# A change to a kernel

A Trainium2 kernel in raw Bass. Each change is traced through the code before it is run; then its result is given, and at the end why.

## The inputs

From the reference program:

~~~python
kernel_name = 'mk_gnn_ffn_d2_gnn_r8_6c7230'
~~~

The reference program's inputs, by name, type and shape:

~~~text
x: float32 [3750, 256]
src: int32 [60000]
dst: int32 [60000]
edge_attr_20: float32 [60000, 20]
edge_type_8: int32 [60000]
L0_gnn_conv_weights: float32 [8, 4, 256, 64]
L0_gnn_attn_l: float32 [8, 4, 64]
L0_gnn_attn_r: float32 [8, 4, 64]
L0_gnn_h_bias: float32 [256]
L0_ffn_sW1: float32 [256, 256]
L0_ffn_sb1: float32 [256]
L0_ffn_sW2: float32 [256, 128]
L0_ffn_sb2: float32 [128]
L0_ffn_sW3: float32 [128, 256]
L0_ffn_sb3: float32 [256]
L0_ffn_eW1: float32 [4, 256, 128]
L0_ffn_eb1: float32 [4, 128]
L0_ffn_eW2: float32 [4, 128, 64]
L0_ffn_eb2: float32 [4, 64]
L0_ffn_eW3: float32 [4, 64, 256]
L0_ffn_eb3: float32 [4, 256]
L0_ffn_gW: float32 [256, 4]
L0_ffn_gb: float32 [4]
L1_gnn_Wf1: float32 [20, 256]
L1_gnn_bf1: float32 [256]
L1_gnn_Wf2: float32 [256, 256]
L1_gnn_bf2: float32 [256]
L1_gnn_Wu1: float32 [256, 256]
L1_gnn_bu1: float32 [256]
L1_gnn_Wu2: float32 [256, 256]
L1_gnn_bu2: float32 [256]
L1_gnn_gamma: float32 [256]
L1_gnn_beta: float32 [256]
L1_ffn_gate_w: float32 [256, 16]
L1_ffn_gate_b: float32 [16]
L1_ffn_w1: float32 [16, 256, 512]
L1_ffn_w2: float32 [16, 256, 512]
L1_ffn_w3: float32 [16, 512, 256]
~~~

## The kernel

This version passes the check below. Parts that the changes do not touch are left out, as marked.

~~~python
from contextlib import ExitStack
import concourse.bass as bass
from concourse import mybir
ALU = mybir.AluOpType
ACT = mybir.ActivationFunctionType
AX = mybir.AxisListType
F32 = mybir.dt.float32
BF16 = mybir.dt.bfloat16
U16 = mybir.dt.uint16
I32 = mybir.dt.int32
P = 128
NODES, D = 3750, 256
NT = -(-NODES // P)
TAIL = NODES - (NT - 1) * P
PADN = NT * P
# ... lines 16 to 19 left out
K = 4
ET = 588
TS = ET + -(-EJ // P)
# ... lines 23 to 25 left out
assert 0 < EV <= EJ and (EDGES + NT * (K * P - 1)) // (K * P) <= ET // K and ET % (3 * K) == 0
LATE = 152
COLS0 = 32, 32, 187, EJ - LATE - 251
COLS1 = 71, ET // K - 4, 30, 10, EJ - (ET // K - 4) - 40 - 71 - 59, 59
assert sum(COLS0) + LATE == EJ == sum(COLS1)
RELS, HEADS, HD = 8, 4, 64
FW = D + HEADS
# ... lines 33 to 35 left out
MT = 74
assert (2 * NODES + EX1 * (P - 1)) // P <= MT
RAMP = 640
# ... lines 39 to 44 stand in the diff
    def __enter__(self):
        self.ctx.__enter__()
        return self
# ... lines 48 to 54 left out
    def sb(self, name, shape, dt=F32):
        return self.ctx.enter_context(self.nc.sbuf_tensor(f"{self.name}_{name}", shape, dt))
    def ps(self, name, shape, dt=F32):
        return self.ctx.enter_context(self.nc.psum_tensor(f"{self.name}_{name}", shape, dt))
    def sem(self, name):
        self.sems.append(self.nc.alloc_semaphore(name=f"{self.name}_{name}"))
        return self.sems[-1]
# ... lines 62 to 66 left out
        self.eng, self.sem, self.n = eng, sem, 0
# ... lines 68 to 71 left out
def bcast(ap, dims):
    return bass.AP(ap.tensor, ap.offset, [list(ap.ap[0])] + [list(d) for d in dims])
# ... lines 74 to 77 left out
        self.eng, self.sem, self.start, self.n = eng, sem, start, 0
# ... lines 79 to 84 left out
def wait_positive(eng, sem, n):
    if not isinstance(n, int) or n > 0:
        eng.wait_ge(sem, n)
def keep_apart(eng):
    eng.nop(nofuse=True)
def flat(ap, pattern="p a b -> p (a b)"):
    return ap.rearrange(pattern)
# ... lines 92 to 101 left out
def constants(nc, c, a, x_res, dst, src, typ, dst_loaded, src_loaded):
    with Stage(nc, "const") as s:
        made, dv, edged, placed = s.sem("made"), s.sem("dv"), s.sem("edged"), s.sem("placed")
# ... lines 105 to 113 left out
        def _(pool):
            nc.gpsimd.memset(x_res[:, NT - 1, :], 0.0).then_inc(made, 1)
            nc.gpsimd.iota(ramp_i[:, :], pattern=[[1, RAMP]], base=0, channel_multiplier=0).then_inc(made, 1)
            nc.gpsimd.memset(c["ident"][:, :], 0.0).then_inc(made, 1)
            nc.gpsimd.memset(c["before"][:, :], 1.0).then_inc(made, 1)
            nc.gpsimd.memset(c["upto"][:, :], 1.0).then_inc(made, 1)
            nc.gpsimd.memset(c["beyond"][:, :], 1.0).then_inc(made, 1)
            pool.wait_ge(made, 6)
            nc.gpsimd.affine_select(out=c["ident"][:, :], in_=c["ident"][:, :], compare_op=ALU.not_equal, fill=1.0,
                                    base=0, pattern=[[-1, P]], channel_multiplier=1).then_inc(made, 1)
            nc.gpsimd.affine_select(out=c["before"][:, :], in_=c["before"][:, :], compare_op=ALU.is_gt, fill=0.0,
                                    base=0, pattern=[[1, P]], channel_multiplier=-1).then_inc(made, 1)
            nc.gpsimd.affine_select(out=c["beyond"][:, :], in_=c["beyond"][:, :], compare_op=ALU.is_ge, fill=0.0,
# ... lines 127 to 130 left out
        def _(dve):
            nc.vector.memset(dst[96:P, EV:EJ], PADN).then_inc(edged, 1)
            nc.vector.memset(src[96:P, EV:EJ], PADN).then_inc(edged, 1)
            nc.vector.memset(typ[96:P, EV:EJ], 0).then_inc(edged, 1)
            nc.vector.memset(c["place"][:, :], 0.0).then_inc(placed, 1)
            dve.wait_ge(placed, 1)
            nc.vector.memset(c["place"][:, NT - 1:NT], 1.0).then_inc(dv, 1)
# ... lines 138 to 144 stand in the diff
            nc.vector.tensor_copy(c["beforeb"][:, :], c["before"][:, :]).then_inc(dv, 1)
            for q in range(3):
                nc.vector.tensor_copy(c["thrice"][32 * q:32 * q + 32, :], c["ident"][32 * q:32 * q + 32, 32 * q:32 * q + 32]).then_inc(dv, 1)
def positions(nc, name, c, n_part, n_free, bins, bin_f, pos_f, lane_f, tile_f, tile_bin, group=1, side=None):
# ... lines 149 to 151 left out
    with Stage(nc, name) as s:
# ... lines 153 to 160 left out
        dv, pe_s = s.sem("dv"), s.sem("pe")
# ... lines 162 to 165 left out
        before = c["before"]
# ... lines 167 to 171 left out
        def _(pe):
            pe.wait_ge(counted, 1)
            nc.tensor.matmul(pp[0:bins, 0, 0:1], cnt[q, :], c["ones"][q, 0:1], start=True, stop=True).then_inc(pe_s, 1)
# ... lines 175 to 180 left out
            nc.tensor.matmul(pp[0:1, 3, :], c["ones"][0:bins, 0:1], reached[:, :], start=True, stop=True).then_inc(pe_s, 1)
# ... lines 182 to 243 left out
def layer_norm(nc, name, c, x_res, xnT, table=None, add=False, side=None, fill=None, gate=None, stats=None, between=None, ahead=None):
    SL, BEHIND = 5, 2
    assert NT % SL == 0
    with Stage(nc, name) as s:
# ... lines 248 to 251 left out
        dv, seen, var_ready, std_ready = s.sem("dv"), s.sem("seen"), s.sem("var_ready"), s.sem("std_ready")
        row_ready, turned, copied, added = s.sem("row_ready"), s.sem("turned_done"), s.sem("copied"), s.sem("added")
# ... lines 254 to 264 left out
        def _(dve):
            v = nc.vector
            if stats is None:
                with dve.Fori(0, NT) as t:
                    v.bn_stats(flat(st[:, bass.ds(t, 1), :]), flat(x_res[:, bass.ds(t, 1), :])).then_inc(seen, 1)
# ... lines 270 to 281 left out
            def normalise(t, i, u):
                wait_positive(dve, turned, t - SL + 1)
# ... lines 284 to 288 left out
                v.tensor_scalar(row[u][:, :], x, rstd[:, bass.ds(t, 1)], shift[:, bass.ds(t, 1)], ALU.mult, ALU.add).then_inc(row_ready, 1)
# ... lines 290 to 299 left out
        def _(act):
            act.wait_ge(var_ready, 1)
            nc.scalar.activation(t0[:, :], var[:, :], ACT.Sqrt, bias=c["ln_eps"][:, 0:1]).then_inc(std_ready, 1)
            def keep(t, i, u):
                act.wait_ge(turned, t + 1)
                nc.scalar.activation(xnT[:, :, bass.ds(t * P, P)], pst[u][:, :, :], ACT.Copy).then_inc(copied, 1)
            tiles(act, keep)
        @block.tensor
        def _(pe):
            def turn(t, i, u):
# ... lines 310 to 312 left out
                    ins = nc.tensor.transpose(pst[u][:, h, :], row[u][:, h * P:(h + 1) * P], c["ident"][:, :])
                ins.then_inc(turned, 1)
# ... lines 315 to 359 left out
def rank(nc, name, c, binb, bins, tiles, stride, addr_i, tile_bin, group, busy=None, side=None, keep=None):
    SIZE = group * P
    shift = SIZE.bit_length() - 1
    SLOTS = 4
    with Stage(nc, name) as s:
        mask = s.sb("mask", [P, bins, EJ], BF16)
        total, incl, base, rest = (s.sb(n, [bins, EJ]) for n in ("total", "incl", "base", "rest"))
        middle, parts = s.sb("middle", [bins, EJ], BF16), s.sb("parts", [96, EJ], BF16)
# ... lines 368 to 374 left out
        dv, masked, totalled, rounded, ended = (s.sem(n) for n in ("dv", "masked", "totalled", "rounded", "ended"))
# ... lines 376 to 381 left out
        def _(pe):
# ... lines 383 to 404 left out
            nc.tensor.matmul(ptiles[0:1, :], c["ones"][0:bins, 0:1], reached[:, :], start=True, stop=True).then_inc(counted, 1)
        @block.vector
        def _(dve):
# ... lines 408 to 410 left out
            for b in range(bins):
                v.tensor_scalar(mask[:, b, :], binb.out[:, :], float(b), None, ALU.is_equal).then_inc(masked, 1)
# ... lines 413 to 460 left out
def edge_records(nc, c, a, x_res, dst, src, typ, dst_loaded, src_loaded, rec0, rec1, empty1, addr0, addr1, bins0, bins1, table0, late):
    with Stage(nc, "keys") as k:
        empty0 = k.sb("empty0", [P, ET // TABLE0_PARTS, W0])
# ... lines 464 to 466 left out
        def fill(s):
            cleared, filled, zeroed = s.sem("cleared"), s.sem("filled"), s.sem("zeroed")
            def programs(block):
                @block.gpsimd
                def _(pool):
                    nc.gpsimd.memset(attr[96:P, EV:EJ, :], 0.0).then_inc(zeroed, 1)
                    pool.wait_ge(zeroed, 1)
                    nc.gpsimd.memset(empty0[:, :, :], 0.0).then_inc(cleared, 1)
# ... lines 475 to 481 stand in the diff
                @block.sync
                def _(sp):
                    sp.wait_ge(cleared, 3)
                    rows0 = table0.rearrange("(p t) w -> p t w", p=P)[:, 0:ET, :].rearrange("p (i t) w -> p i t w", i=TABLE0_PARTS)
                    for i in range(TABLE0_PARTS):
                        sp.dma_start(rows0[:, i], empty0[:, :, :]).then_inc(filled, 16)
                    sp.dma_start(x_res[:, 0:NT - 1, :], a["x"][0:(NT - 1) * P, :].rearrange("(t p) d -> p t d", p=P)).then_inc(x_loaded, 16)
                    sp.dma_start(x_res[0:TAIL, NT - 1, :], a["x"][(NT - 1) * P:NODES, :]).then_inc(x_loaded, 16)
# ... lines 490 to 493 left out
        def send(s):
            sender = Sender(nc, s, table0, rec0, addr0, 0, COLS0[0])
            kept = s.sem("attr_kept")
            def programs(block):
# ... lines 498 to 501 left out
                def _(act):
                    act.wait_ge(attr_loaded, 48)
                    nc.scalar.activation(rec1[:, :, 0:NG], attr[:, :, :], ACT.Copy).then_inc(kept, 1)
# ... lines 505 to 534 left out
def place_edges(nc, c, late, placed, stored, side, more):
# ... lines 536 to 538 left out
    with Stage(nc, "place0") as s:
        lane_is = [s.sb(f"lane_is{u}", [P, C, P]) for u in range(2)]
        tile_is = [s.sb(f"tile_is{u}", [P, C, ET]) for u in range(2)]
        whole, part, source, none = s.sb("whole", [P, ET], I32), s.sb("part", [P, ET], I32), s.sb("source", [P, ET]), s.sb("none", [P, ET])
        found = s.ps("found", [P, 1024])
        dv, marked, summed = (s.sem(n) for n in ("dv", "marked", "summed"))
# ... lines 545 to 556 left out
        def _(pe):
            for j in chunks:
                for i in range(C):
                    first, last = j + i == 0, j * C + i == LATE - 1
                    pe.wait_ge(marked, j * (C + 1) + i + 2)
                    for lo, hi in ((0, 512), (512, ET)):
                        ins = nc.tensor.matmul(found[:, lo:hi], lane_is[j % 2][:, i, :], tile_is[j % 2][:, i, lo:hi], start=first, stop=last)
                ins.then_inc(summed, 1)
        @block.vector
        def _(dve):
            v, do = nc.vector, Chain(dve, dv)
            for j in chunks:
                u, cols = j % 2, slice(j * C, (j + 1) * C)
                wait_positive(dve, summed, j - 1)
                v.tensor_tensor(lane_is[u][:, :, :], bcast(c["ramp"][:, 0:P], [[0, C], [1, P]]),
                                late.lane[:, cols].unsqueeze(2).broadcast_to([P, C, P]), ALU.is_equal).then_inc(marked, 1)
                for i in range(C):
                    e = j * C + i
                    v.tensor_scalar(tile_is[u][:, i, :], c["ramp"][:, 0:ET], late.tile[:, e:e + 1], late.value[:, e:e + 1],
# ... lines 576 to 582 stand in the diff
            do(v.tensor_scalar(part[:, :], whole[:, :], 7, None, ALU.bitwise_and))
            do(v.tensor_copy(placed[:, :, 2], part[:, :]))
            do(v.tensor_scalar(whole[:, :], whole[:, :], 3, None, ALU.logical_shift_right))
            do(v.tensor_copy(source[:, :], whole[:, :]))
            do(v.scalar_tensor_tensor(out=source[:, :], in0=placed[:, :, 2], scalar=float(PADN), in1=source[:, :], op0=ALU.mult, op1=ALU.add))
            do(v.tensor_tensor(placed[:, :, 0], source[:, :], none[:, :], ALU.add))
class ProjectionWeights:
    def __init__(self, nc, s, a):
        self.nc, self.a = nc, a
        self.w, self.wr = s.sb("w", [P, 2, RELS, FW]), s.sb("wr", [P, 2, RELS * HEADS])
        self.al, self.ar = s.sb("al", [P, RELS, D]), s.sb("ar", [P, RELS, D])
        self.prod = s.sb("prod", [P, RELS * D])
        self.w_loaded, self.a_loaded, self.made = s.sem("w_loaded"), s.sem("a_loaded"), s.sem("w_made")
    def load(self, sp):
        cw = self.a["L0_gnn_conv_weights"].rearrange("r h (c p) d -> c p r h d", p=P)
        for k in range(2):
            for r in range(RELS):
                sp.dma_start(self.w[:, k, r, 0:D].rearrange("p (h d) -> p h d", h=HEADS), cw[k, :, r]).then_inc(self.w_loaded, 16)
        for t, name in ((self.al, "L0_gnn_attn_l"), (self.ar, "L0_gnn_attn_r")):
            sp.dma_start(flat(t[:, :, :]), rows(self.a[name].rearrange("r h d -> (r h d)"))).then_inc(self.a_loaded, 16)
    STEPS = 8
    def make(self, dve, n):
        v = self.nc.vector
        k, vec, dest = [(0, self.al, self.w[:, 0, :, D:FW]), (0, self.ar, self.wr[:, 0, :].rearrange("p (r h) -> p r h", r=RELS)),
                        (1, self.al, self.w[:, 1, :, D:FW]), (1, self.ar, self.wr[:, 1, :].rearrange("p (r h) -> p r h", r=RELS))][n // 2]
        if n == 0:
            dve.wait_ge(self.w_loaded, 16 * 2 * RELS)
            dve.wait_ge(self.a_loaded, 32)
        wait_positive(dve, self.made, n)
        if n % 2 == 0:
            v.tensor_tensor(self.prod[:, :].rearrange("p (r f) -> p r f", r=RELS), self.w[:, k, :, 0:D], vec[:, :, :], ALU.mult).then_inc(self.made, 1)
        else:
            v.tensor_reduce(dest, self.prod[:, :].rearrange("p (r h d) -> p r h d", r=RELS, h=HEADS), AX.X, ALU.add).then_inc(self.made, 1)
def project(nc, m, xnT, er, feat, out, stored, send_side):
    w, wr = m.w, m.wr
    with Stage(nc, "proj") as s:
        xs = [s.sb(f"xs{u}", [P, 2, P]) for u in range(2)]
        ps = [s.ps(f"ps{r}", [P, 512]) for r in range(7)]
# ... lines 621 to 633 stand in the diff
                    keep_apart(sp)
                    sp.wait_ge(ev_v, (i * 2 + u + 1) * MOVES_V)
                    keep_apart(sp)
                    sp.dma_start(fv[bass.ds(i * 2 + u, 1)].rearrange("a p r f -> (a p) r f"), out[u][:, :, :]).then_inc(stored[u], 16)
# ... lines 638 to 643 stand in the diff
                    wait_positive(dve, stored[u], i * 16)
                    for r in range(ON_ACT, RELS):
                        dve.wait_ge(mm, t * RELS + r + 1)
                        v.tensor_copy(out[u][:, r, :], ps[r % 7][:, 0:FW]).then_inc(ev_v, 1)
                    dve.wait_ge(er_done, t + 1)
                    v.tensor_copy(flat(er[:, bass.ds(t, 1), :]), pe_er[:, 0:RELS * HEADS]).then_inc(ev_v, 1)
# ... lines 650 to 653 left out
        def _(act):
            def take(t, u):
                nc.scalar.activation(xs[u][:, :, :], xnT[:, :, bass.ds(t * P, P)], ACT.Copy).then_inc(xs_ready, 1)
            def tile(t, u, i, last=False):
# ... lines 658 to 661 left out
                for r in range(ON_ACT):
                    act.wait_ge(mm, t * RELS + r + 1)
                    nc.scalar.activation(out[u][:, r, :], ps[r][:, 0:FW], ACT.Copy).then_inc(ev_a, 1)
# ... lines 665 to 673 left out
        def _(pe):
            def tile(t, u, first=False):
                pe.wait_ge(xs_ready, t + 1)
                for r in range(RELS):
                    if r == RELS - 1:
                        pe.wait_ge(ev_a, t * ON_ACT + 1)
                    elif not first and r == 0:
                        pe.wait_ge(ev_v, (t - 1) * MOVES_V + RELS - ON_ACT)
# ... lines 682 to 702 left out
def attend(nc, c, a, er, acc, x_res, rec1, addr1, table0, table1, feat, bins0, placed, more):
    GROUPS, SLOTS, DEPTH = ET // K, 4, 4
# ... lines 705 to 707 left out
    ROWS = 2 * K * HEADS
    four = range(SLOTS)
    with Stage(nc, "att") as s:
        recs = s.sb("recs", [P, ET, W0])
        rowidx = s.sb("rowidx", [P, ET], I32)
        typ = s.sb("typ", [P, ET, RELS], BF16)
# ... lines 714 to 720 stand in the diff
        keep = [s.sb(f"keep{u}", [P, HEADS]) for u in four]
        f = [s.sb(f"f{u}", [P, K, HEADS, H1]) for u in range(2)]
        ert = s.sb("ert", [P, K, HEADS, RELS])
        ers, z = s.sb("ers", [P, K, HEADS]), s.sb("z", [P, K, HEADS])
        tmax, drop = s.sb("tmax", [P, HEADS]), s.sb("drop", [P, HEADS])
        mnew = [s.sb(f"mnew{u}", [P, HEADS]) for u in four]
        binf, fresh, reset = s.sb("binf", [1, GROUPS]), s.sb("fresh", [1, GROUPS]), s.sb("reset", [P, GROUPS])
        mparts = s.sb("mparts", [P, 2, HEADS], BF16)
        erparts = s.sb("erparts", [P, 3, NT, RELS * HEADS], BF16)
        rest = s.sb("rest", [P, NT, RELS * HEADS])
# ... lines 731 to 733 left out
        pmax = s.ps("pmax", [P, K, HEADS, P])
        pT, pE = s.ps("pT", [P, 1024], BF16), s.ps("pE", [ROWS, 1024], BF16)
        terms = s.ps("terms", [P, 2, K, 2 * RELS * HEADS])
        per, pme = terms[:, 0, :, :], terms[:, 1, :, :]
        psum = s.ps("psum", [P, 512])
        bias = s.sb("bias", [P, D])
# ... lines 740 to 746 stand in the diff
        fresh_ready, fresh_spread = s.sem("fresh_ready"), s.sem("fresh_spread")
        me_ready, keep_ready, below_ready, ex_ready = (s.sem(n) for n in ("me_ready", "keep_ready", "below_ready", "ex_ready"))
# ... lines 749 to 751 left out
        def in_steps(eng, step):
# ... lines 753 to 756 left out
            with eng.Fori(2, GROUPS // SLOTS) as i:
                for u in four:
# ... lines 759 to 766 left out
        def _(sp):
            sp.dma_start(recs[:, :, :], table0.rearrange("(p t) w -> p t w", p=P)[:, 0:ET, :]).then_inc(loaded, 16)
            sp.dma_start(bias[:, :], rows(a["L0_gnn_h_bias"])).then_inc(bias_loaded, 16)
            sp.wait_ge(loaded, 16)
        @block.gpsimd
        def _(pool):
# ... lines 773 to 775 left out
            for g in range(GROUPS):
# ... lines 777 to 780 left out
                for k in range(K):
                    nc.gpsimd.indirect_dma_start(
                        out=got[u][:, k, :], out_offset=None, in_=feat,
# ... lines 784 to 789 left out
            for u in four:
# ... lines 791 to 793 left out
        def _(dve):
            v, do = nc.vector, Chain(dve, ready)
            do(v.tensor_copy(erparts[:, 0], er[:, :, :]))
            do(v.tensor_tensor(rest[:, :, :], er[:, :, :], erparts[:, 0], ALU.subtract))
# ... lines 798 to 803 stand in the diff
                v.tensor_reduce(select[:, :], c["ident"][0:ROWS, 0:ROWS].rearrange("r (q k h) -> r k q h", q=2, k=K), AX.XY, ALU.add).then_inc(ready, 1)
            with_bins = Chain(dve, fresh_ready)
            v.memset(fresh[:, 0:1], 1.0)
# ... lines 807 to 809 left out
            v.tensor_tensor(x_res[:, :, :], x_res[:, :, :], bcast(bias[:, :], [[0, NT], [1, D]]), ALU.add).then_inc(ready, 1)
# ... lines 811 to 814 left out
            v.tensor_tensor(recs[:, :, 1:3], recs[:, :, 1:3], placed[:, :, 1:3], ALU.add).then_inc(merged, 1)
            dve.wait_ge(merged, 2)
            v.tensor_tensor(typ[:, :, :], bcast(c["ramp"][:, 0:RELS], [[0, ET], [1, RELS]]),
# ... lines 818 to 824 stand in the diff
                def running_maximum(out, done):
                    v.scalar_tensor_tensor(out=out, in0=mnew[s3][:, :], scalar=reset[:, bass.ds(g2, 1)], in1=tmax[:, :],
                                           op0=ALU.add, op1=ALU.max).then_inc(done, 1)
                if 1 in parts:
                    at = [spread_at(s1, q) for q in range(2)]
                    dve.wait_ge(er_ready, g1 + 1)
                    v.tensor_tensor(ert[:, :, :, :], per[:, :, 0:RELS * HEADS].rearrange("p k (r h) -> p k h r", r=RELS),
# ... lines 832 to 838 stand in the diff
                if 4 in parts:
                    bin4 = bin_of(dve, g4)
                if 1 in parts:
                    dve.wait_ge(picked, g1 + 1)
                    v.tensor_reduce(ers[:, :, :], ert[:, :, :, :], AX.X, ALU.add).then_inc(ers_ready, 1)
                if 3 in parts:
# ... lines 845 to 847 left out
                    v.tensor_tensor(f[(u - 3) % 2][:, 0:n, :, 0:HD], got[s3][:, 0:n, 0:D].rearrange("p k (h d) -> p k h d", h=HEADS),
                                    ex[:, 0:n, :].unsqueeze(3).broadcast_to([P, n, HEADS, HD]), ALU.mult).then_inc(f_ready, 1)
                if 1 in parts:
                    dve.wait_ge(got_s[s1], ((i + 1) if u else i) * 16 * K)
                    dve.wait_ge(ers_ready, g1 + 1)
                    v.tensor_tensor(z[:, :, :], ers[:, :, :], got[s1][:, :, D:FW], ALU.add).then_inc(z_ready, 1)
                if 4 in parts:
                    dve.wait_ge(sum_ready, g4 + 1)
                    dve.wait_ge(shrunk_ready, (g4 + 1) * HEADS)
                    v.tensor_tensor(flat(flat(acc[:, bass.ds(bin4, 1), :, :], "p a b c -> p a (b c)")), flat(shrunk[:, :, :]), psum[:, 0:HEADS * H1], ALU.add).then_inc(acc_done, 1)
                if 1 in parts:
                    dve.wait_ge(z_ready, g1 + 1)
                    v.scalar_tensor_tensor(out=e[s1][:, :, :], in0=z[:, :, :], scalar=SLOPE, in1=z[:, :, :], op0=ALU.mult, op1=ALU.max).then_inc(e_done, 1)
                if 2 in parts:
                    dve.wait_ge(max_ready, g2 + 1)
                    v.tensor_reduce(tmax[:, :], pmax[:, :, :, :].rearrange("p k h e -> p h k e"), AX.XY, ALU.max).then_inc(tmax_ready, 1)
                if 1 in parts:
                    dve.wait_ge(high, g1 + 1)
                    v.tensor_tensor(at[1], e[s1][:, :, :], at[0], ALU.subtract).then_inc(e_ready, 1)
# ... lines 867 to 882 left out
        def _(act):
            nc.scalar.activation(acc[:, :, :, :].rearrange("p t h f -> p t (h f)"), bcast(c["ramp"][:, 0:HEADS * H1], [[0, NT], [1, HEADS * H1]]),
                                 ACT.Copy, scale=0.0).then_inc(zeroed, 1)
            act.wait_ge(zeroed, 1)
            def step(t, i, u, parts):
                s1, s2, s3, s4 = ((u - d) % SLOTS for d in (1, 2, 3, 4))
                def products(k):
                    for h in range(HEADS):
                        nc.scalar.activation(f[(u - 3) % 2][:, k, h, 0:HD], got[s3][:, k, h * HD:(h + 1) * HD], ACT.Copy,
                                             scale=ex[:, k, h:h + 1]).then_inc(last_ready, 1)
                if 3 in parts:
# ... lines 894 to 897 left out
                    nc.scalar.activation(ex[:, :, :], below[:, :, :], ACT.Exp).then_inc(ex_ready, 1)
                    wait_positive(act, sum_ready, g - 1)
                    nc.scalar.activation(f[(u - 3) % 2][:, :, :, HD], below[:, :, :], ACT.Exp).then_inc(col_ready, 1)
# ... lines 901 to 911 stand in the diff
                if 1 in parts:
                    g = t - 1
                    act.wait_ge(e_done, g + 1)
                    wait_positive(act, spread_turned, g - 3)
                    nc.scalar.activation(spread_at(s1, 0), e[s1][:, :, :], ACT.Copy).then_inc(high, 1)
# ... lines 917 to 923 stand in the diff
                    wait_positive(act, acc_done, g)
                    act.wait_ge(keep_ready, g + 1)
                    for h in range(HEADS):
                        nc.scalar.activation(shrunk[:, h, :], flat(acc[:, bass.ds(bin3, 1), h, :]), ACT.Copy,
                                             scale=keep[s3][:, h:h + 1]).then_inc(shrunk_ready, 1)
                if 1 in parts:
                    g = t - 1
                    act.wait_ge(spread_turned, g + 1)
                    wait_positive(act, max_ready, g - 1)
                    nc.scalar.activation(flat(eT[(u - 1) % 2][:, :, :]), pE[:, 0:HEADS * P], ACT.Copy).then_inc(eT_ready, 1)
# ... lines 934 to 937 left out
                    nc.scalar.activation(keep[s2][:, :], drop[:, :], ACT.Exp).then_inc(keep_ready, 1)
            in_steps(act, step)
        @block.tensor
# ... lines 941 to 947 stand in the diff
                    for k in ks:
                        if k >= ON_DVE:
                            pe.wait_ge(last_ready, g * LAST + (k - ON_DVE + 1) * HEADS)
                        ins = nc.tensor.matmul(psum[:, 0:HEADS * H1], oh[s3][:, k, :], flat(f[(u - 3) % 2][:, k, :, :]), start=(k == 0), stop=(k == K - 1))
                    return ins
                if 3 in parts:
                    g = t - 3
                    wait_positive(pe, acc_done, g)
                    pe.wait_ge(col_ready, g + 1)
                    pe.wait_ge(f_ready, g + 1)
# ... lines 958 to 967 stand in the diff
                if 0 in parts:
                    pe.wait_ge(ohT_ready, t + 1)
                    wait_positive(pe, picked, t)
                    for k in range(K):
                        for n in range(3):
                            ins = nc.tensor.matmul(per[:, k, 0:RELS * HEADS], ohT[u][:, k, :], flat(erparts[:, n, bass.ds(bin0, 1), :]),
                                                   start=(n == 0), stop=(n == 2))
                    ins.then_inc(er_ready, 1)
                if 1 in parts:
# ... lines 977 to 979 left out
                    for h in range(HEADS):
                        ins = nc.tensor.transpose(pE[:, h * P:(h + 1) * P], spread[s1][:, h, :], c["identb"][:, :])
                    ins.then_inc(spread_turned, 1)
                if 2 in parts:
# ... lines 984 to 986 left out
                    for k in range(K):
                        for n in range(2):
                            ins = nc.tensor.matmul(pme[:, k, 0:HEADS], ohT[s2][:, k, :], mparts[:, n, :], start=(n == 0), stop=(n == 1))
# ... lines 990 to 992 left out
                if 1 in parts:
                    g = t - 1
# ... lines 995 to 1001 stand in the diff
                    ins.then_inc(max_ready, 1)
            in_steps(pe, step)
def make_consts(s):
# ... lines 1005 to 1011 stand in the diff
    with Stage(nc, "join") as s:
        rden = s.sb("rden", [P, NT, HEADS])
        dv = s.sem("dv")
        block = s.block()
        @block.vector
        def _(dve):
            v, do = nc.vector, Chain(dve, dv)
# ... lines 1019 to 1022 left out
            do(v.tensor_tensor(heads, heads, flat(rden[:, :, :]).unsqueeze(2).broadcast_to([P, NT * HEADS, HD]), ALU.mult))
            do(v.tensor_tensor(xh, xh, heads, ALU.add))
def route(nc, name, c, gate, mask, top, side=None):
    E = gate.experts
    with Stage(nc, name) as s:
        pr, score, down = s.sb("pr", [P, NT, E]), s.sb("score", [P, NT, E]), s.sb("down", [P, E])
        red = s.sb("red", [P, NT])
        shifted, powers, dv = (s.sem(k) for k in ("shifted", "powers", "dv"))
# ... lines 1031 to 1089 left out
def mixture(nc, c, m, xnT, x_res, mask, top, st, side):
    G, N = 3, 3 * P
# ... lines 1092 to 1094 left out
    with Stage(nc, "mixf") as s:
        gate = s.sb("gate", [P, NT, EX0])
        s1, s2 = s.sb("s1", [P, 2, N]), s.sb("s2", [P, N])
# ... lines 1098 to 1101 left out
        dv, biased, joined, seen = (s.sem(n) for n in ("dv", "biased", "joined", "seen"))
# ... lines 1103 to 1166 left out
        def _(act):
# ... lines 1168 to 1170 left out
            def group(i, first=False):
                for j in range(6):
# ... lines 1173 to 1175 left out
                    dest, bias = (s1[:, j, :], b1[:, j:j + 1]) if j < 2 else (h1[:, j - 2, :], eb1[:, j - 2:j - 1])
                    nc.scalar.activation(dest, banks[order1[j]][:, 0:N], ACT.Relu, bias=bias).then_inc(r1, 1)
                for j in range(5):
# ... lines 1179 to 1182 left out
                    if j == 0:
                        nc.scalar.activation(s2[:, :], bank[:, 0:N], ACT.Relu, bias=b2[:, 0:1]).then_inc(r2, 1)
                    else:
                        nc.scalar.activation(h2[0:64, j - 1, :], bank[0:64, 0:N], ACT.Relu, bias=eb2[:, j - 1:j]).then_inc(r2, 1)
# ... lines 1187 to 1190 left out
        def _(dve):
# ... lines 1192 to 1201 left out
            v.tensor_tensor(e3w[64:65, :, :], e3w[64:65, :, :], bcast(b3[64:65, :], [[0, EX0], [1, D]]), ALU.add).then_inc(joined, 1)
            def group(i):
                count = Steps(dve, added, i * G * 5)
                for t in range(G):
# ... lines 1206 to 1218 left out
                    v.bn_stats(flat(st[:, bass.ds(i * G + t, 1), :]), x).then_inc(seen, 1)
# ... lines 1220 to 1222 left out
def convolve(nc, c, a, agg, table1, xtab, bins1):
    GROUPS, SLOTS = ET1 // K, 3
    EARLY = 9
    N = K * P
    ROWS = 6 * NG
    with Stage(nc, "conv") as s:
        two, three = range(2), range(SLOTS)
# ... lines 1230 to 1240 left out
        oh = [s.sb(f"onehot{u}", [P, K, P]) for u in three]
        filt = s.sb("filt", [P, K, D])
        msg = [s.sb(f"msg{u}", [P, K, D]) for u in three]
        pT = s.ps("pT", [ROWS, N], BF16)
# ... lines 1245 to 1247 left out
        loaded, prep, w_cut, w_placed, dv = (s.sem(n) for n in ("loaded", "prep", "w_cut", "w_placed", "dv"))
        wf1_loaded, early_loaded, all_loaded = (s.sem(n) for n in ("wf1_loaded", "early_loaded", "all_loaded"))
        h_ready, attr_ready, turned, attrT_ready = (s.sem(n) for n in ("h_ready", "attr_ready", "turned", "attrT_ready"))
        layer1, act_ready, filtered, oh_ready = (s.sem(n) for n in ("layer1", "act_ready", "filtered", "oh_ready"))
# ... lines 1252 to 1292 left out
        def _(act):
            act.wait_ge(loaded, LOADED)
            act.wait_ge(early_loaded, 16)
            def step(t, i, u, parts):
                s1, s2 = (u - 1) % 3, (u - 2) % 3
# ... lines 1298 to 1314 left out
        def _(pe):
            pe.wait_ge(loaded, LOADED)
            pe.wait_ge(w_placed, 16 * 6)
            def step(t, i, u, parts):
                s1, s2, s3, s4 = ((u - d) % 3 for d in range(1, 5))
# ... lines 1320 to 1323 left out
                        ins = nc.tensor.transpose(pT[:, k * P:(k + 1) * P], flat(attr[s1][:, k, :, :, :], "p a b n -> p (a b n)"), c["identb"][:, :])
# ... lines 1325 to 1420 left out
def update(nc, c, a, agg, x_res, sums):
    G, N = NT // 3, 3 * P
    LEFT = NODES - (G - 1) * N
    with Stage(nc, "upd") as s:
        two = range(2)
# ... lines 1426 to 1431 left out
        scale, shift = s.sb("scale", [P, 2]), s.sb("shift", [P, 2])
# ... lines 1433 to 1438 left out
        loaded, dv = s.sem("loaded"), s.sem("dv")
        turned, copied, layer1, act1, layer2, kept = (s.sem(n) for n in ("turned", "copied", "layer1", "act1", "layer2", "kept"))
# ... lines 1441 to 1460 left out
                        ins = nc.tensor.transpose(pa[h][:, j * P:(j + 1) * P], agg[:, i * 3 + j, h * P:(h + 1) * P], c["ident"][:, :])
# ... lines 1462 to 1490 left out
                    ins = nc.tensor.transpose(back[t % 4][:, h * P:(h + 1) * P], col[i % 2][:, h, j * P:(j + 1) * P], c["ident"][:, :])
                ins.then_inc(returned, 1)
        @block.scalar
        def _(act):
# ... lines 1495 to 1499 left out
            def bend(i):
                for h in two:
                    act.wait_ge(layer1, i * 2 + h + 1)
                    wait_positive(act, layer2, (i - 1) * 2)
                    nc.scalar.activation(h1[i % 2][:, h, :], p1[h][:, 0:N], ACT.Silu, bias=b1[:, h:h + 1]).then_inc(act1, 1)
# ... lines 1505 to 1511 left out
            nc.scalar.activation(scale[:, :], mv[:, :, 1], ACT.Sqrt, bias=c["bn_eps"][:, 0:1]).then_inc(std_ready, 1)
            act.wait_ge(scale_ready, 1)
            for i in range(G):
                wait_positive(act, returned, (i - 1) * 3)
                for h in two:
                    nc.scalar.activation(col[i % 2][:, h, :], hT[:, h, i * N:(i + 1) * N], ACT.Identity,
                                         bias=shift[:, h:h + 1], scale=scale[:, h:h + 1]).then_inc(taken, 1)
# ... lines 1519 to 1551 left out
def routed(nc, c, a, mask, top, x_res, xtab, total):
    with Stage(nc, "rt") as S:
# ... lines 1554 to 1560 left out
        two = range(2)
# ... lines 1562 to 1570 left out
        with Stage(nc, "pick") as s:
            tmp, red = s.sb("tmp", [P, NT, EX1]), s.sb("red", [P, NT])
            dv, cleared = s.sem("dv"), s.sem("cleared")
            block = s.block()
            @block.gpsimd
            def _(pool):
                nc.gpsimd.iota(token[:, :], pattern=[[P, NT]], base=1, channel_multiplier=1).then_inc(cleared, 1)
            @block.sync
            def _(sp):
                sp.dma_start(total[0:(NT - 1) * P, :].rearrange("(t p) d -> p t d", p=P), x_res[:, 0:NT - 1, :]).then_inc(based, 16)
                sp.dma_start(total[(NT - 1) * P:NODES, :], x_res[0:TAIL, NT - 1, :]).then_inc(based, 16)
# ... lines 1582 to 1589 left out
                    do(v.scalar_tensor_tensor(out=last, in0=c["beyond"][:, :], scalar=100.0, in1=last, op0=ALU.mult, op1=ALU.add))
# ... lines 1591 to 1595 left out
        with Stage(nc, "place") as s:
# ... lines 1597 to 1602 left out
            id_f, none = s.sb("id_f", [P, MT]), s.sb("none", [P, MT])
            found = s.ps("found", [P, 2, MT])
            dv, numbered, tiled, marked, summed = (s.sem(n) for n in ("dv", "numbered", "tiled", "marked", "summed"))
# ... lines 1606 to 1623 left out
            def _(dve):
# ... lines 1625 to 1627 left out
                v.tensor_scalar(free_row[:, :], number[:, 0:1], float(NODES), None, ALU.add).then_inc(numbered, 1)
                for j in chunks:
# ... lines 1630 to 1634 left out
                    v.tensor_tensor(tile_is[u][:, :, :], bcast(c["ramp"][:, 0:MT], [[0, C], [1, MT]]), wide(tile_f[:, cols], MT), ALU.is_equal).then_inc(tiled, 1)
                    v.tensor_tensor(lane_is[u][:, :, :], bcast(c["ramp"][:, 0:P], [[0, C], [1, P]]), wide(lane_f[:, cols], P), ALU.is_equal).then_inc(marked, 1)
                    dve.wait_ge(tiled, j + 1)
                    v.tensor_tensor(parts[u][:, :, 0, :], tile_is[u][:, :, :], wide(number[:, lo:lo + C], MT), ALU.mult).then_inc(marked, 1)
                    v.tensor_tensor(parts[u][:, :, 1, :], tile_is[u][:, :, :], wide(top[k][:, lo:lo + C], MT), ALU.mult).then_inc(marked, 1)
# ... lines 1640 to 1647 left out
        with Stage(nc, "moe") as s:
# ... lines 1649 to 1652 left out
            pT = s.ps("pT", [P, 2, P])
# ... lines 1654 to 1657 left out
            turned, xT_ready, up, gate_ready, hid_ready, down = (
                s.sem(n) for n in ("turned", "xT_ready", "up", "gate_ready", "hid_ready", "down"))
# ... lines 1660 to 1688 left out
            def _(pool):
                BEHIND = 4
                pool.wait_ge(based, 32)
                for t in range(MT + BEHIND):
                    if t < MT:
                        if t >= 2:
                            pool.wait_ge(turned, t - 1)
# ... lines 1696 to 1717 left out
            def _(pe):
                def step(i, u, parts):
                    t, w = i * 2 + u, 1 - u
                    if 0 in parts:
# ... lines 1722 to 1725 left out
                            ins = nc.tensor.transpose(pT[:, h, :], got[u][:, h * P:(h + 1) * P], c["ident"][:, :])
                        ins.then_inc(turned, 1)
# ... lines 1728 to 1748 left out
            def _(act):
                def step(i, u, parts):
                    t, w = i * 2 + u, 1 - u
                    if 0 in parts:
                        act.wait_ge(turned, t + 1)
                        if 2 in parts:
                            act.wait_ge(up, t - 1)
                        nc.scalar.activation(xT[u][:, :, :], pT[:, :, :], ACT.Copy).then_inc(xT_ready, 1)
# ... lines 1757 to 1761 left out
                    if 2 in parts:
                        act.wait_ge(down, t - 1)
                        wait_positive(act, added, (t - 3) * 16)
                        nc.scalar.activation(y[u][:, :], p3[u][:, :], ACT.Copy, scale=weights[:, bass.ds(t - 2, 1)]).then_inc(y_ready[u], 1)
                in_steps(act, step)
            @block.vector
            def _(dve):
                def step(i, u, parts):
                    t, w = i * 2 + u, 1 - u
                    if 1 in parts:
# ... lines 1772 to 1774 left out
                        nc.vector.tensor_tensor(hid[w][:, :], gatev[:, :], p2[w][:, :], ALU.mult).then_inc(hid_ready, 1)
                in_steps(dve, step)
def store(nc, total, out):
    with Stage(nc, "store") as s:
        stored = s.sem("stored")
        block = s.block()
        @block.sync
        def _(sp):
# ... lines 1783 to 1789 stand in the diff
    xtab2 = nc.dram_tensor("xtab2", (PADN, D), F32).ap()
    total = nc.dram_tensor("total", (NODES + P, D), F32).ap()
    with Stage(nc, "all") as S:
# ... lines 1793 to 1795 left out
        with Stage(nc, "recs1") as R:
# ... lines 1797 to 1800 left out
            with Stage(nc, "l0") as L:
                er = L.sb("er", [P, NT, RELS * HEADS])
                placed = L.sb("placed", [P, ET, 3])
# ... lines 1804 to 1877 left out
~~~

## The check

Each version is built for the chip and then run in the instruction-level simulator with its race detector on. The run must end, and the outputs must be finite and agree with the reference within bounds. A version can fail by a data race, a semaphore race, a deadlock, NaN or inf, wrong values, a read of memory that it has not written, or a refusal by the build. The simulator fills memory that was never written with NaN and refuses most reads of bytes that still belong to an earlier tile.

## Change 1, to the kernel above

~~~diff
--- before.py
+++ after.py
@@ -39,6 +39,7 @@
 assert ET <= RAMP
 LN_EPS, BN_EPS, SLOPE = 1e-5, 1e-5, 0.2
 BIG = float(2.0 ** 100)
+NOWHERE = RELS * PADN
 class Stage:
     def __init__(self, nc, name):
         self.nc, self.name, self.ctx, self.sems, self.open = nc, name, ExitStack(), [], None
@@ -138,7 +139,6 @@
             nc.vector.memset(c["ones"][:, :], 1.0).then_inc(dv, 1)
             nc.vector.memset(c["ln_eps"][:, :], LN_EPS).then_inc(dv, 1)
             nc.vector.memset(c["bn_eps"][:, :], BN_EPS).then_inc(dv, 1)
-            nc.vector.memset(c["minus_big"][:, :], -BIG).then_inc(dv, 1)
             dve.wait_ge(made, 10)
             nc.vector.tensor_copy(c["ramp"][:, :], ramp_i[:, :]).then_inc(dv, 1)
             nc.vector.tensor_copy(c["identb"][:, :], c["ident"][:, :]).then_inc(dv, 1)
@@ -475,7 +475,7 @@
                     nc.gpsimd.memset(empty1[:, :, :], 0.0).then_inc(zeroed, 1)
                     nc.gpsimd.memset(rec1[:, :, NG + 2:W1], 0.0).then_inc(zeroed, 1)
                     pool.wait_ge(cleared, 1)
-                    nc.gpsimd.memset(empty0[:, :, 0:1], float(NODES)).then_inc(cleared, 1)
+                    nc.gpsimd.memset(empty0[:, :, 0:1], float(NOWHERE)).then_inc(cleared, 1)
                     nc.gpsimd.memset(empty0[:, :, 1:2], -1.0).then_inc(cleared, 1)
                     pool.wait_ge(zeroed, 3)
                     nc.gpsimd.memset(empty1[:, :, NG + 1:NG + 2], -1.0).then_inc(zeroed, 1)
@@ -576,7 +576,7 @@
                                     ALU.is_equal, ALU.mult).then_inc(marked, 1)
             dve.wait_ge(summed, len(chunks))
             do(v.tensor_copy(whole[:, :], found[:, 0:ET]))
-            do(v.tensor_scalar(none[:, :], found[:, 0:ET], 0.5, -float(NODES), ALU.is_gt, ALU.mult))
+            do(v.tensor_scalar(none[:, :], found[:, 0:ET], 0.5, -float(NOWHERE), ALU.is_gt, ALU.mult))
             do(v.tensor_scalar(part[:, :], whole[:, :], 255, None, ALU.bitwise_and))
             do(v.tensor_copy(placed[:, :, 1], part[:, :]))
             do(v.tensor_scalar(whole[:, :], whole[:, :], 8, None, ALU.logical_shift_right))
@@ -621,13 +621,16 @@
         pe_er = s.ps("er", [P, 512])
         xs_ready = s.sem("xs_ready")
         mm, er_done, ev_a, ev_v = s.sem("multiplied"), s.sem("er_done"), s.sem("moved_act"), s.sem("moved_dve")
+        nowhere, made_up, nowhere_stored = s.sb("nowhere", [1, FW]), s.sem("made_up"), s.sem("nowhere_stored")
         send = send_side(s)
         block = s.block()
         ON_ACT = 5
         MOVES_V = RELS - ON_ACT + 1
         @block.sync
         def _(sp):
-            fv = feat.rearrange("(r t p) f -> t p r f", r=RELS, p=P)
+            sp.wait_ge(made_up, 2)
+            sp.dma_start(feat[NOWHERE:NOWHERE + 1, :], nowhere[:, :]).then_inc(nowhere_stored, 16)
+            fv = feat[0:RELS * PADN, :].rearrange("(r t p) f -> t p r f", r=RELS, p=P)
             with sp.Fori(0, NT // 2) as i:
                 for u in range(2):
                     sp.wait_ge(ev_a, (i * 2 + u + 1) * ON_ACT)
@@ -638,6 +641,8 @@
         @block.vector
         def _(dve):
             v = nc.vector
+            v.memset(nowhere[:, 0:D], 0.0).then_inc(made_up, 1)
+            v.memset(nowhere[:, D:FW], -BIG).then_inc(made_up, 1)
             def tiles(i):
                 for u in range(2):
                     t = i * 2 + u
@@ -714,7 +719,8 @@
         got = [s.sb(f"got{u}", [P, K, FW]) for u in four]
         oh = [s.sb(f"onehot{u}", [P, K, P]) for u in four]
         ohT = [s.sb(f"onehotT{u}", [P, K, P], BF16) for u in four]
-        away = [s.sb(f"away{u}", [P, K, P], BF16) for u in four]
+        oh_halves = [t[:, :, :].bitcast(BF16).rearrange("p k (n two) -> p k n two", two=2)[:, :, :, 1] for t in oh]
+        apart = s.sb("apart", [P, P], BF16)
         e = [s.sb(f"e{u}", [P, K, HEADS]) for u in four]
         spread = [s.sb(f"spread{u}", [P, HEADS, ROWS], BF16) for u in four]
         eT = [s.sb(f"eT{u}", [ROWS, HEADS, P], BF16) for u in range(2)]
@@ -740,7 +746,7 @@
         loaded, prep, ready, bias_loaded, zeroed, merged = (s.sem(n) for n in ("loaded", "prep", "ready", "bias_loaded", "zeroed", "merged"))
         got_s = [s.sem(f"got_s{u}") for u in four]
         sent = [s.sem(f"sent{u}") for u in four]
-        oh_ready, away_ready, turned, ohT_ready, er_ready = (s.sem(n) for n in ("oh_ready", "away_ready", "turned", "ohT_ready", "er_ready"))
+        oh_ready, turned, ohT_ready, er_ready = (s.sem(n) for n in ("oh_ready", "turned", "ohT_ready", "er_ready"))
         picked, ers_ready, z_ready, e_done, high, e_ready = (s.sem(n) for n in ("picked", "ers_ready", "z_ready", "e_done", "high", "e_ready"))
         spread_turned, eT_ready, max_ready, tmax_ready = (s.sem(n) for n in ("spread_turned", "eT_ready", "max_ready", "tmax_ready"))
         mnew_ready, drop_ready, m_high, m_ready = (s.sem(n) for n in ("mnew_ready", "drop_ready", "m_high", "m_ready"))
@@ -798,6 +804,7 @@
             do(v.tensor_copy(erparts[:, 1], rest[:, :, :]))
             v.tensor_tensor(erparts[:, 2], rest[:, :, :], erparts[:, 1], ALU.subtract).then_inc(ready, 1)
             v.memset(mnew[3][:, :], 0.0).then_inc(ready, 1)
+            v.tensor_scalar(apart[:, :], c["ident"][:, :], -1.0, BIG, ALU.add, ALU.mult).then_inc(ready, 1)
             for u in four:
                 v.memset(spread[u][:, :, :], 0.0).then_inc(ready, 1)
             with nc.allow_low_precision("ones and zeros"):
@@ -818,7 +825,7 @@
                             recs[:, :, 2].unsqueeze(2).broadcast_to([P, ET, RELS]), ALU.is_equal).then_inc(ready, 1)
             dve.wait_ge(fresh_spread, 1)
             v.tensor_scalar(reset[:, :], psum[:, 0:GROUPS], -BIG, None, ALU.mult).then_inc(ready, 1)
-            dve.wait_ge(ready, 13)
+            dve.wait_ge(ready, 14)
             def step(t, i, u, parts):
                 s1, s2, s3, s4 = ((u - d) % SLOTS for d in (1, 2, 3, 4))
                 g1, g2, g3, g4 = (t - d for d in (1, 2, 3, 4))
@@ -832,7 +839,6 @@
                                     typ[:, bass.ds(g1 * K, K), :].unsqueeze(2).broadcast_to([P, K, HEADS, RELS]), ALU.mult).then_inc(picked, 1)
                 if 0 in parts:
                     wait_positive(dve, sum_ready, t - 3)
-                    wait_positive(dve, away_ready, t - 3)
                     dest = recs[:, bass.ds(t * K, K), 1]
                     v.tensor_tensor(oh[u][:, :, :], bcast(c["ramp"][:, 0:P], [[0, K], [1, P]]),
                                     dest.unsqueeze(2).broadcast_to([P, K, P]), ALU.is_equal).then_inc(oh_ready, 1)
@@ -901,11 +907,6 @@
                     act.wait_ge(ex_ready, g + 1)
                     act.wait_ge(got_s[s3], ((i + 1) if u == 3 else i) * 16 * K)
                     products(ON_DVE)
-                if 0 in parts:
-                    act.wait_ge(oh_ready, t + 1)
-                    wait_positive(act, max_ready, t - 3)
-                    wait_positive(act, turned, t - 3)
-                    nc.scalar.activation(away[u][:, :, :], oh[u][:, :, :], ACT.Identity, bias=c["minus_big"][:, 0:1], scale=BIG).then_inc(away_ready, 1)
                 if 3 in parts:
                     for k in range(ON_DVE + 1, K):
                         products(k)
@@ -917,7 +918,7 @@
                 if 0 in parts:
                     act.wait_ge(turned, t + 1)
                     wait_positive(act, me_ready, t - 3)
-                    nc.scalar.activation(flat(ohT[u][:, :, :]), pT[:, 0:K * P], ACT.Identity, bias=c["ones"][:, 0:1], scale=1.0 / BIG).then_inc(ohT_ready, 1)
+                    nc.scalar.activation(flat(ohT[u][:, :, :]), pT[:, 0:K * P], ACT.Copy).then_inc(ohT_ready, 1)
                 if 3 in parts:
                     g = t - 3
                     bin3 = bin_of(act, g)
@@ -941,7 +942,7 @@
         def _(pe):
             pe.wait_ge(fresh_ready, 2)
             nc.tensor.matmul(psum[:, 0:GROUPS], c["ones"][0:1, 0:P], fresh[:, :], start=True, stop=True).then_inc(fresh_spread, 1)
-            pe.wait_ge(ready, 13)
+            pe.wait_ge(ready, 14)
             def step(t, i, u, parts):
                 s1, s2, s3 = ((u - d) % SLOTS for d in (1, 2, 3))
                 def sums(g, ks):
@@ -958,10 +959,10 @@
                     sums(g, range(ON_DVE))
                 if 0 in parts:
                     bin0 = bin_of(pe, t)
-                    pe.wait_ge(away_ready, t + 1)
+                    pe.wait_ge(oh_ready, t + 1)
                     wait_positive(pe, ohT_ready, t)
                     for k in range(K):
-                        ins = nc.tensor.transpose(pT[:, k * P:(k + 1) * P], away[u][:, k, :], c["identb"][:, :])
+                        ins = nc.tensor.transpose(pT[:, k * P:(k + 1) * P], oh_halves[u][:, k, :], c["identb"][:, :])
                     ins.then_inc(turned, 1)
                 if 3 in parts:
                     sums(t - 3, [ON_DVE])
@@ -995,7 +996,7 @@
                     pe.wait_ge(eT_ready, g + 1)
                     wait_positive(pe, tmax_ready, g)
                     for k in range(K):
-                        nc.tensor.matmul(pmax[:, k, :, :], away[s1][:, k, :], bcast(c["identb"][:, :], [[0, HEADS], [1, P]]),
+                        nc.tensor.matmul(pmax[:, k, :, :], apart[:, :], ohT[s1][:, k, :].unsqueeze(1).broadcast_to([P, HEADS, P]),
                                          start=True, stop=False)
                         ins = nc.tensor.matmul(pmax[:, k, :, :], select[:, k:k + 1].broadcast_to([ROWS, P]), eT[(u - 1) % 2][:, :, :],
                                                start=False, stop=True)
@@ -1005,7 +1006,7 @@
     return {
         "ident": s.sb("ident", [P, P]), "identb": s.sb("identb", [P, P], BF16), "ramp": s.sb("ramp", [P, RAMP]),
         "before": s.sb("before", [P, P]), "upto": s.sb("upto", [P, P]), "ones": s.sb("ones", [P, P]),
-        "beyond": s.sb("beyond", [P, 1]), "ln_eps": s.sb("ln_eps", [P, 1]), "bn_eps": s.sb("bn_eps", [P, 1]), "minus_big": s.sb("minus_big", [P, 1]),
+        "beyond": s.sb("beyond", [P, 1]), "ln_eps": s.sb("ln_eps", [P, 1]), "bn_eps": s.sb("bn_eps", [P, 1]),
         "beforeb": s.sb("beforeb", [P, P], BF16), "place": s.sb("place", [P, 2 * NT], BF16), "thrice": s.sb("thrice", [96, 32], BF16),
     }
 def join_attention(nc, acc, x_res):
@@ -1783,7 +1784,7 @@
             sp.dma_start(out.rearrange("(p t) d -> p (t d)", p=NODES // NT), total[0:NODES, :].rearrange("(p t) d -> p (t d)", p=NODES // NT)).then_inc(stored, 16)
             sp.wait_ge(stored, 16)
 def graph_layers(nc, a, out):
-    feat = nc.dram_tensor("feat", (RELS * PADN, FW), F32).ap()
+    feat = nc.dram_tensor("feat", (RELS * PADN + 1, FW), F32).ap()
     table0 = nc.dram_tensor("table0", (P * TS, W0), F32).ap()
     table1 = nc.dram_tensor("table1", (P * TS1, W1), F32).ap()
     xtab = nc.dram_tensor("xtab", (PADN, D), F32).ap()
~~~

### Trace

1. Hunks in order.
 - `NOWHERE = RELS * PADN` = 8 × 3840 = 30720.
 - `constants` and `make_consts` drop `minus_big`, and with it one `dv` increment.
 - `empty0` column 0 becomes 30720, and `none` subtracts 30720.
 - `project` gains the tile `nowhere` [1, 260], semaphores `made_up` and `nowhere_stored`, two DVE memsets and one SP DMA into `feat` row 30720. `fv` is cut to 30720 rows.
 - `attend` replaces `away` by `oh_halves` and `apart`, drops `away_ready` and raises `ready` from 13 to 14. The transpose reads `oh_halves`, `ohT` becomes a plain copy, and the first `pmax` matmul becomes `apart` against `ohT`.
 - `feat` grows to 30721 rows.

2. Is the `ready` count right? The increments are `erparts` 0, `rest`, `erparts` 1 and `erparts` 2 (4), `mnew[3]` (5), four `spread` (9), `select` (10), `x_res` (11), `typ` (12) and `reset` (13). `apart` makes 14. Both printed waits say 14, and the PE reads `apart` only after its wait. After the removed memset the vector block of `constants` waits only at `wait_ge(made, 10)`, which is another semaphore, and never on `dv`.

3. Is `oh_halves` a legal operand with the right values? `t.bitcast(BF16)` turns [P, 4, 128] fp32 into [P, 4, 256] bf16, and index 1 of each pair is the upper half. For 1.0 that is 0x3F80, and for 0.0 it is 0. The start is 2 bytes into the word, which the Trainium skill's SBUF page allows for bf16 (a multiple of the element size). The stride of two is only slower. The output `pT[:, k*P:(k+1)*P]` is contiguous bf16 of even length, so each transposed pair fills an aligned word.

4. Reuse of `oh[u]`. At t = 4, DVE overwrites slot 0 after `sum_ready >= 1`. The sums of group 0 come at PE step 3 and its transpose at step 0. TensorE matmuls complete in program order, so both readers are finished. At t = 10, `sum_ready >= 7` covers group 6, which is the same slot. The last group follows the same rule. The PE now waits `oh_ready >= t + 1`, which the DVE gives in the same step.

5. Reuse of `ohT`. The new `pmax` reader for group g runs in step g + 1. The PE waited for `ohT[g]` before its `er` matmuls in step g, at the printed `wait_ge(ohT_ready, t + 1)`. ACT overwrites slot 0 at t = 4 after `me_ready >= 1`. The `pme` matmuls of group 0 are in step 2, later than its `pmax` in step 1. `pT` is rewritten only after `ohT_ready >= t`. Removing ACT's `max_ready` wait guarded `away`, which no longer exists; the later `wait_positive(act, max_ready, g - 1)` for `eT` stays. No new circular wait appears: DVE's one-hot for t needs only sums of t - 4 and earlier.

6. Values. `apart[p, m]` = (ident - 1) × 2^100, which is 0 on the diagonal and -2^100 elsewhere, exact in bf16. The product gives `apart[dest(e), m]`, equal to the old mask for a real edge. For an empty slot the destination is -1, so the column is 0 where the old code gave -BIG. Does a false maximum enter? The gathered row supplies -BIG in columns 256 to 259. `per` is 0, z = -BIG, and e = max(-0.2 BIG, -BIG) = -0.2 BIG. A node with a real edge keeps its real maximum. A node without one gets -0.2 BIG, which the next real score replaces with `keep` = 0 over an accumulator of zeros. For an empty slot `pme` is 0, so its exponential is 0. No infinity arises: sums stay near 2 × 2^100. The result rests on row 30720 holding its values when gathered.

7. Indices. A late slot takes 30720 + (type × 3840 + source) - 30720, exact in fp32 below 2^24. Slots without an edge keep 30720, which is inside the 30721-row tensor. Any bounds argument of the gather sits in left-out lines.

8. Who writes row 30720? DVE issues `v.memset(nowhere[:, 0:D], 0.0)` and `v.memset(nowhere[:, D:FW], -BIG)`, on disjoint columns, each incrementing `made_up`. SP waits `made_up >= 2`, so the DMA source is complete. The DMA then does `.then_inc(nowhere_stored, 16)`. `fv` covers rows 0 to 30719, so the tile stores do not touch row 30720.

9. Who waits `nowhere_stored`? The name is new, so every use must be in the diff, and the diff has only its creation and its increment. SP goes straight on to `Fori(0, NT // 2)`. For i = 0 it waits `ev_a >= 5` and `ev_v >= 4`, then issues a store on `stored[0]`. The middle and last trips (i = 7, i = 14) also use only `stored[u]`. The vector block begins directly after the SP loop, so there is no trailing wait.

10. Could `stored[u]` stand in? DVE waits `stored[u] >= i * 16`, which speaks of later DMAs on the SP queue. The DMA page of the Trainium skill says completion is not FIFO per issuing engine. The small one-row copy and the 128-partition stores use different engine sets, and by the same page placing two DMAs on one queue is not a substitute for a wait on the completion semaphore. The strongly ordered increment helps on shared engines, but it is not the program's own wait. A checker that treats one queue as completing in order would accept it; one going by each DMA's own semaphore would not.

11. What follows from the missing wait? Three things depend on that DMA having finished: the `nowhere` tile is given back when `proj` closes, the gathers of `attend` read row 30720, and `nowhere_stored` belongs to the stage. `Stage.sem` appends each `alloc_semaphore` to `self.sems`, a list whose evident use is at the stage's exit, though `__exit__` is left out. If the exit clears it for reuse, sixteen increments are pending with nothing ordering them before the clear. An engine barrier or drain does not wait for this SP DMA.

12. Weighing. The attention algebra, the slot reuse and the `ready` counts close. The open fault is the unawaited one-row DMA. Its semaphore would be cleared or released at the close of `proj`, before `attend` issues a gather, so an unordered increment against that clear is likely met first. The `feat` row and the `nowhere` bytes would come second, as a data race, if the waits on `stored[u]` do not already cover them. A pass remains possible if same-queue completion or the stage exit supplies the order. The forecast is a semaphore race.

Verdict before the run: it fails with a semaphore race (chance of passing: 36 in 100).

### Result

The version failed with a semaphore race.

~~~text
SemaphoreRace: Pool (I-2472) clears semaphore 113:proj_nowhere_stored from 16 to 0 but is not ordered after these increments of it, which may then land after it:
  SP (I-1454) (incremented it to 16)
~~~

## Trying a fix

Steps 9 and 11 found it: I-1454 is SP's one-row DMA, whose increment takes `proj_nowhere_stored`, semaphore 113, to 16; I-2472 is Pool's clear to 0. SP needs a completion wait before leaving `proj`. After its loop, that wait also protects the `nowhere` tile and row 30720.

~~~diff
--- before.py
+++ after.py
@@ -639,4 +639,5 @@
                     keep_apart(sp)
                     sp.dma_start(fv[bass.ds(i * 2 + u, 1)].rearrange("a p r f -> (a p) r f"), out[u][:, :, :]).then_inc(stored[u], 16)
+            sp.wait_ge(nowhere_stored, 16)
         @block.vector
         def _(dve):
~~~

The DMA is the only source of `nowhere_stored` and gives exactly 16, so the wait can be met and orders the increment before SP's end of `proj`. The stage exit likely joins the engines before Pool clears. No count or space total changes. The remaining risk is a fault in `attend` that the race hid, such as a gather bound in left-out lines that excludes row 30720; the traced algebra and slot reuse make a pass likely. Chance of passing: 86 in 100.

The patched version passed the check.

The passing run confirms that SP's closing wait orders the sixteen increments before Pool's clear, and that no fault hidden behind the race remains in this check; the patched version was not run on a chip. It cures the fault and keeps the whole change. By the same rule, the wait could also stand directly after that DMA. That the stage exit joins the engines was a guess at left-out lines.

## Why change 1 failed

The rule comes from the message: a clear must be ordered after every earlier increment of that semaphore. The DMA page of the Trainium skill gives the ground: the full count of a DMA's own semaphore is the ordering an author has. Before change 1 neither this DMA nor its semaphore existed.

Harm on a chip is not shown. DVE waits for full counts of later stores, and a strongly ordered increment lands after earlier writes of its engine. By that page the 128-partition stores use all 16 engines, the row copy's among them.

The trace in hindsight. The forecast was right, and for the right cause. Step 9 decided it: the name is new, so the diff shows all its uses, a creation and one increment. Step 11 took the clear at the left-out stage exit as evident; the message confirms a Pool clear. The result also settles step 10's doubt: the checker did not take the `stored[u]` waits as ordering the row's increments. The data race named second, on row 30720 and the `nowhere` bytes, is not reported, and nothing printed shows that there was one; the wait in the patched version covers those bytes too. The passing run supports the closures of steps 2 to 7, in the simulator.

To carry over. When a change adds a DMA with a semaphore of its own inside a stage whose semaphores are cleared at its end, find the wait for that semaphore's full count before the stage closes; waits on later DMAs of the same queue did not satisfy this checker.
